# A change to a kernel

A Trainium2 kernel in Tile. Each change is traced through the code before it is run; then its result is given, and at the end why.

## The inputs

From the reference program:

~~~python
kernel_name = 'mk_gnn_resnorm_d1_gnn_r8_a28e6c'
def setup_inputs(seed: int=0):
    np.random.seed(seed)
    _w = jnp.asarray
    def _rec_inputs():
        import jax
        import jax.numpy as jnp
        _gk = jax.random.key(seed)
        x = -0.0005121 + 1.001 * jax.random.normal(jax.random.fold_in(_gk, 1), (6250, 64), jnp.float32)
        src = jax.random.randint(jax.random.fold_in(_gk, 2), (200000,), 0, 6250, jnp.int32)
        dst = jax.random.randint(jax.random.fold_in(_gk, 3), (200000,), 0, 6250, jnp.int32)
        _o = jnp.argsort(dst, stable=True)
        src = src[_o]
        dst = dst[_o]
        edge_attr_32 = 0.000196303 + 1.00016 * jax.random.normal(jax.random.fold_in(_gk, 11), (200000, 32), jnp.float32)
        edge_attr_9 = 1.05584e-05 + 1.00008 * jax.random.normal(jax.random.fold_in(_gk, 12), (200000, 9), jnp.float32)
        node_vec = 0.00452826 + 1.00397 * jax.random.normal(jax.random.fold_in(_gk, 14), (6250,), jnp.float32)
        return (x, src, dst, edge_attr_32, edge_attr_9, node_vec)
    x, src, dst, edge_attr_32, edge_attr_9, node_vec = _rec_inputs()
    def _L0_gnn_setup():
        import jax, jax.numpy as jnp
        import numpy as np
        N = 6250
        E = 100000
        F = 64
        M = 9
        D = 32
        H = 64
        AVG_DEG = E / N
        key = jax.random.key(seed)
        ks = jax.random.split(key, 14)
        features = jax.random.normal(ks[0], (N, F), jnp.float32)
        edge_index = jax.random.randint(ks[1], (2, E), 0, N)
        edge_attr = jax.random.normal(ks[2], (E, D), jnp.float32)
        edge_sh = jax.random.normal(ks[3], (E, M), jnp.float32)
        c_noise = jax.random.normal(ks[4], (N,), jnp.float32)
        W1 = jax.random.normal(ks[5], (D, H), jnp.float32) / np.sqrt(D)
        b1 = jnp.zeros((H,), jnp.float32)
        W2 = jax.random.normal(ks[6], (H, M), jnp.float32) / np.sqrt(H)
        b2 = jnp.zeros((M,), jnp.float32)
        W_tp = jax.random.normal(ks[7], (F, M, F), jnp.float32) / np.sqrt(F * M)
        Wn1 = jax.random.normal(ks[8], (1, H), jnp.float32)
        bn1 = jnp.zeros((H,), jnp.float32)
        Wn2 = jax.random.normal(ks[9], (H, 2 * F), jnp.float32) / np.sqrt(H)
        bn2 = jnp.zeros((2 * F,), jnp.float32)
        return dict(features=features, edge_index=edge_index, edge_attr=edge_attr, edge_sh=edge_sh, c_noise=c_noise, W1=W1, b1=b1, W2=W2, b2=b2, W_tp=W_tp, Wn1=Wn1, bn1=bn1, Wn2=Wn2, bn2=bn2)
    _L0_gnn_all = _L0_gnn_setup()
    _L0_gnn_in = {k: v for k, v in _L0_gnn_all.items() if k in ('W1', 'b1', 'W2', 'b2', 'W_tp', 'Wn1', 'bn1', 'Wn2', 'bn2')}
    del _L0_gnn_all
    return {'x': x, 'src': src, 'dst': dst, 'edge_attr_32': edge_attr_32, 'edge_attr_9': edge_attr_9, 'node_vec': node_vec, 'L0_gnn_W1': _L0_gnn_in['W1'], 'L0_gnn_b1': _L0_gnn_in['b1'], 'L0_gnn_W2': _L0_gnn_in['W2'], 'L0_gnn_b2': _L0_gnn_in['b2'], 'L0_gnn_W_tp': _L0_gnn_in['W_tp'], 'L0_gnn_Wn1': _L0_gnn_in['Wn1'], 'L0_gnn_bn1': _L0_gnn_in['bn1'], 'L0_gnn_Wn2': _L0_gnn_in['Wn2'], 'L0_gnn_bn2': _L0_gnn_in['bn2']}
~~~

## The kernel

This version passes the check below.

~~~python
from contextlib import ExitStack
import concourse.bass as bass
import concourse.tile as tile
from concourse import mybir
from concourse._compat import with_exitstack
F32 = mybir.dt.float32
I32 = mybir.dt.int32
F16 = mybir.dt.float16
F32R = mybir.dt.float32r
AF = mybir.ActivationFunctionType
ALU = mybir.AluOpType
AX = mybir.AxisListType
P = 128
N, F, M, D, H, E = 6250, 64, 9, 32, 64, 200000
NJ = 49
NPAD = P * NJ
NT = (E + P - 1) // P
KB = 16
NBLK = (NT + KB - 1) // KB
W = 8
WM = W * M
ZT = 8
FB = 2
AHEAD = 6
LB = 2
Q = 4
J = 7
SPG = range(7, NBLK, 6)
SPR = 22
EPS = 1e-5
KH = 8
NROW = NPAD + P
NACC = 4
def rows(ap, n):
    return bass.AP(tensor=ap.tensor, offset=ap.offset, ap=[[0, n]] + [list(s) for s in ap.ap])
def pair(q):
    return [g for g in (2 * q - 1, 2 * q) if 0 <= g < NBLK]
def picked(g):
    return Q - (3 * g % 8 < 3)
def tiles(g):
    return min(KB, NT - g * KB)
@with_exitstack
def gnn_resnorm_kernel(ctx: ExitStack, tc: tile.TileContext, x, src, dst, dst_row, ea, sh, cn,
                       w1, b1, w2, b2, wtp, wn1, bn1, wn2, bn2, out):
    nc = tc.nc
    consts = ctx.enter_context(tc.tile_pool(name="consts", bufs=1))
    dram = ctx.enter_context(tc.tile_pool(name="dram", bufs=1, space=bass.MemoryType.DRAM))
    src_i = consts.tile([P, NBLK * KB], I32)
    dst_i = consts.tile([P, NBLK * KB], I32)
    w1bd = consts.tile([P, 2 * H], F32)
    b1c = consts.tile([P, 1], F32)
    w2bd = consts.tile([P, 2, M], F32)
    b2r = consts.tile([P, M], F32)
    wtc2 = consts.tile([P, 5, F], F32)
    flag_i = consts.tile([1, 1], I32)
    gam = consts.tile([P, NJ, F], F32)
    xb = consts.tile([P, NJ, F], F32)
    eps = consts.tile([P, 1], F32)
    with ExitStack() as fast:
        loads = fast.enter_context(tc.tile_pool(name="loads", bufs=3))
        work = fast.enter_context(tc.tile_pool(name="work", bufs=2))
        gath = fast.enter_context(tc.tile_pool(name="gath", bufs=AHEAD + 1))
        keep = fast.enter_context(tc.tile_pool(name="keep", bufs=1))
        psum = fast.enter_context(tc.tile_pool(name="psum", bufs=1, space=bass.MemoryType.PSUM))
        late = fast.enter_context(tc.tile_pool(name="late", bufs=2))
        hs, hs_dma = {}, {}
        def gather(g):
            hs[g] = gath.tile([P, KB, F], F32, tag="hs", name=f"hs{g}")
            hs_dma[g] = [nc.gpsimd.indirect_dma_start(
                out=hs[g][:, t - g * KB, :], out_offset=None, in_=x,
                in_offset=bass.IndirectOffsetOnAxis(ap=src_i[:, t:t + 1], axis=0))
                for t in range(g * KB + (g in SPG), g * KB + tiles(g) - picked(g))]
        src_r = keep.tile([len(SPG), P], I32)
        def load_rows(g, e0):
            for e in range(e0, min(e0 + SPR, P), 8):
                n = min(8, min(e0 + SPR, P) - e)
                _, vs = nc.values_load_multi_w_load_instructions(
                    src_r[SPG.index(g):SPG.index(g) + 1, e:e + n], engines=[mybir.EngineType.SP],
                    min_val=0, max_val=NPAD - 1,
                    skip_runtime_bounds_check_because="src is below N, as for the gathers")
                for k in range(n):
                    nc.sync.dma_start(hs[g][e + k:e + k + 1, 0, :], x[bass.ds(vs[k], 1), :])
        ident = keep.tile([P, P], F32)
        ident2 = keep.tile([P, F], F32)
        w2p = keep.tile([P, D], F32)
        b2c = keep.tile([P, 1], F32)
        xs = [keep.tile([P, J, F, J], F32R, name=f"xs{i}") for i in range(2)]
        wi = keep.tile([P, W], F32)
        nf = keep.tile([P, 2 * P], F32)
        lo = keep.tile([P, NBLK], F32)
        nk = keep.tile([P, J], F32)
        li = keep.tile([P, J], F32)
        zt = keep.tile([P, 4, 5, KB, W], F32)
        rel = keep.tile([P, NBLK * KB], F32)
        nid = keep.tile([P, NBLK], F32)
        first_f = keep.tile([KB, NBLK], F32)
        bad = keep.tile([P, 4], F32)
        ext = keep.tile([P, 4], F32)
        C = NBLK * Q
        jl = keep.tile([P, C], F32)
        kd = dram.tile([C, P], F16, name="kd")
        cn_d = dram.tile([P, NJ], F32, name="cn_d")
        cn_v = cn_d.rearrange("p j -> (p j)")
        wn1c = keep.tile([H, 1], F32)
        bn1c = keep.tile([H, 1], F32)
        wn2a = keep.tile([H + 1, 2 * F], F32)
        ht = [keep.tile([H + 1, 4, P], F32, name=f"ht{k}") for k in range(2)]
        def setup(temp):
            for t in (w1bd, w2bd, w2p, b2c):
                nc.vector.memset(t, 0.0)
            nc.sync.dma_start(src_i[:, 0:AHEAD * KB], src[:, 0:AHEAD * KB])
            for q in range(4):
                nc.sync.dma_start(w1bd[q * D:(q + 1) * D, (q % 2) * H:(q % 2 + 1) * H], w1)
            nc.sync.dma_start(src_i[:, AHEAD * KB:], src[:, AHEAD * KB:])
            xb_r = xb.rearrange("p j f -> p (j f)")
            row_i = xb_r[0:1, 0:NBLK * KB].bitcast(I32)
            nc.scalar.dma_start(row_i, dst[0:1, :])
            first_i = temp.tile([NBLK, KB], I32)
            nc.scalar.dma_start(first_i, dst[0].rearrange("(g k) -> g k", k=KB))
            cn_j = temp.tile([NJ, P], F32)
            nc.scalar.dma_start(cn_j, cn)
            for s in range(2):
                nc.scalar.dma_start(b1c[s * H:(s + 1) * H, :], b1.unsqueeze(1))
            xk = gam.rearrange("p (h l) f -> p h (l f)", h=J)
            x_v = x.rearrange("(p h l) f -> p h (l f)", h=J, l=J)
            for h0, h1 in ((0, 2), (2, 4), (4, 7)):
                nc.scalar.dma_start(xk[:, h0:h1, :], x_v[:, h0:h1, :])
            load(0)
            for s in range(2):
                nc.sync.dma_start(w2p[s * H:(s + 1) * H, s * M:(s + 1) * M], w2)
            nc.sync.dma_start(dst_i, dst)
            lo_i = temp.tile([P, NBLK], I32)
            nc.gpsimd.iota(lo_i, pattern=[[P, NBLK // 2], [P, 2]], base=-P, channel_multiplier=0)
            n_i = temp.tile([P, 2 * P], I32)
            nc.gpsimd.iota(n_i, pattern=[[1, 2 * P]], base=0, channel_multiplier=0)
            sel_i = temp.tile([KB, P], I32)
            nc.gpsimd.iota(sel_i, pattern=[[1, P]], base=0, channel_multiplier=-W)
            p_i = temp.tile([P, 1], I32)
            nc.gpsimd.iota(p_i, pattern=[[1, 1]], base=0, channel_multiplier=1)
            nk_i = temp.tile([P, J], I32)
            nc.gpsimd.iota(nk_i, pattern=[[P, J]], base=0, channel_multiplier=1)
            for g in range(AHEAD):
                gather(g)
            one = temp.tile([1, 1], F32)
            nc.vector.memset(one, 0.0)
            one_o = temp.tile([1, 1], F32)
            nc.scalar.activation(one_o, one, AF.Silu)
            row_f = xb_r[0:1, NBLK * KB:2 * NBLK * KB]
            nc.scalar.copy(row_f, row_i)
            first_t = temp.tile([NBLK, KB], F32)
            nc.scalar.copy(first_t, first_i)
            nc.vector.tensor_copy(nf, n_i)
            pf = temp.tile([P, 1], F32)
            nc.vector.tensor_copy(pf, p_i)
            nc.vector.tensor_scalar(ident, nf[:, 0:P], pf, None, op0=ALU.is_equal)
            nc.vector.tensor_add(ident2, ident[:, 0:F], ident[:, F:P])
            zero = temp.tile([P, 1], F32)
            nc.vector.memset(zero, 0.0)
            for k in range(2):
                nc.vector.memset(ht[k][H:H + 1], 1.0)
            nc.vector.memset(wtc2[F:P, 4], 0.0)
            ones1 = temp.tile([1, P], F32)
            nc.vector.memset(ones1, 1.0)
            nc.vector.memset(eps, EPS)
            nc.vector.tensor_copy(nk, nk_i)
            nc.vector.tensor_copy(wi, n_i[:, 0:W])
            nc.vector.tensor_copy(li, n_i[:, 0:J])
            zt_r = zt.rearrange("p a c k w -> p (a c k w)")
            s_f, kp, kh, rest, t0, t1 = [zt_r[:, k * C:(k + 1) * C] for k in range(6)]
            ti = [t.bitcast(I32) for t in (t0, t1)]
            s_f = s_f.rearrange("p (g k) -> p g k", k=Q)
            nc.vector.tensor_copy(s_f[:, 0:NBLK - 1, :],
                                  src_i.rearrange("p (g k) -> p g k", k=KB)[:, 0:NBLK - 1, KB - Q:])
            nc.vector.tensor_copy(s_f[:, NBLK - 1, :], src_i[:, NT - Q:NT])
            s_f = s_f.rearrange("p g k -> p (g k)")
            nc.vector.tensor_scalar(ti[0], s_f, 2675.0, None, op0=ALU.mult)
            nc.vector.tensor_scalar(ti[0], ti[0], 17, None, op0=ALU.logical_shift_right)
            nc.vector.tensor_copy(kp, ti[0])
            nc.vector.scalar_tensor_tensor(rest, kp, -float(J * J), s_f, op0=ALU.mult, op1=ALU.add)
            nc.vector.tensor_scalar(ti[1], rest, 37.0, None, op0=ALU.mult)
            nc.vector.tensor_scalar(ti[1], ti[1], 8, None, op0=ALU.logical_shift_right)
            nc.vector.tensor_scalar(kh, ti[1], float(P), None, op0=ALU.mult)
            kf = s_f
            nc.vector.tensor_add(kf, kp, kh)
            for c0 in range(0, C, P):
                n = min(P, C - c0)
                p_kt = psum.tile([P, P], F32, tag=("s", "r")[c0 // P % 2], name=f"p_kt{c0}")
                nc.tensor.transpose(p_kt[0:n], kf[:, c0:c0 + n], ident)
                kt = t1[:, c0 // 2:c0 // 2 + P // 2].bitcast(F16)
                nc.scalar.copy(kt[0:n], p_kt[0:n])
                nc.sync.dma_start(kd[c0:c0 + n, :], kt[0:n])
            nc.vector.scalar_tensor_tensor(jl, kh, -float(J) / P, rest, op0=ALU.mult, op1=ALU.add)
            hidden(0, act=False)
            load_keys(0)
            load_keys(LB)
            for c in range(KB // 4):
                for s in range(2):
                    q = c * D + s * M
                    nc.sync.dma_start(b2c[q:q + M, :], b2.unsqueeze(1))
            rel_v = rel.rearrange("p (a b c) -> p a b c", a=2, b=2)
            dst_v = dst_i.rearrange("p (a b c) -> p a b c", a=2, b=2)
            row_v = row_f.rearrange("p (a b c) -> p a b c", a=2, b=2)
            def base(a_):
                p_b = psum.tile([P, 2, KB * P // 4], F32, tag="p1", name=f"p_b{a_}")
                for b_ in range(2):
                    nc.tensor.matmul(p_b[:, b_, 0:NBLK * KB // 4], ones1, row_v[:, a_, b_, :], start=True, stop=True)
                nc.vector.tensor_sub(rel_v[:, a_], dst_v[:, a_], p_b[:, :, 0:NBLK * KB // 4])
            nc.vector.tensor_copy(lo, lo_i)
            sel_a = temp.tile([KB, P], F32)
            nc.vector.tensor_scalar(sel_a, sel_i, -0.5, None, op0=ALU.is_gt)
            sel = temp.tile([KB, P], F32)
            nc.vector.scalar_tensor_tensor(sel, sel_i, W - 0.5, sel_a, op0=ALU.is_lt, op1=ALU.mult)
            pw_i = temp.tile([P, 1], I32)
            nc.vector.tensor_scalar(pw_i, p_i, W - 1, None, op0=ALU.bitwise_and)
            pw = temp.tile([P, 1], F32)
            nc.vector.tensor_copy(pw, pw_i)
            def ids():
                p_nid = psum.tile([P, NBLK], F32, tag="s", name="p_nid")
                nc.tensor.matmul(p_nid, sel, first_f, start=True, stop=True)
                nc.vector.scalar_tensor_tensor(nid, p_nid, pw, lo, op0=ALU.add, op1=ALU.subtract)
            def between(h):
                if h == 0:
                    p_f = psum.tile([KB, NBLK], F32, tag="s", name="p_f")
                    nc.tensor.matmul(p_f, first_t, ident[0:NBLK, 0:NBLK], start=True, stop=True)
                    nc.scalar.copy(first_f, p_f)
                elif h == 1:
                    keys(0)
                    hots(0, 0, Q)
                elif h == 3:
                    p_cn = psum.tile([P, NJ], F32, tag="s", name="p_cn")
                    nc.tensor.matmul(p_cn, cn_j, ident[0:NJ, 0:NJ], start=True, stop=True)
                    cn_s = temp.tile([P, NJ], F32)
                    nc.scalar.copy(cn_s, p_cn)
                    nc.sync.dma_start(cn_d, cn_s)
                    nc.sync.dma_start(wn1c, wn1.rearrange("o h -> h o"))
                    nc.sync.dma_start(bn1c, bn1.unsqueeze(1))
                    gate_load(0)
                    nc.sync.dma_start(wn2a[0:H, :], wn2)
                    nc.sync.dma_start(wn2a[H:H + 1, :], bn2.unsqueeze(0))
                    for q in range(2):
                        n = (M + 1 - q) // 2
                        nc.sync.dma_start(wtc2[q * F:(q + 1) * F, 0:n, :], wtp[:, q:M:2, :])
                    load(LB)
                    with nc.allow_non_contiguous_dma(reason="2048 words, once"):
                        nc.sync.dma_start(src_r, src[:, SPG[0] * KB:NBLK * KB:6 * KB].rearrange("p g -> g p"))
            for h in range(J):
                xh = gam[:, h * J:(h + 1) * J, :].rearrange("p l f -> p f l")
                xp = psum.tile([P, F, J], F32, tag="px" if h in (2, 3) else "pz", name=f"x{h}", bufs=2)
                nc.scalar.copy(xp, xh)
                nc.scalar.copy(xs[0][:, h], xh)
                nc.vector.tensor_sub(xs[1][:, h], xp, xs[0][:, h].bitcast(F32))
                if h == 1:
                    hidden_act(0)
                between(h)
            pick(0, 0)
            keys(1)
            hots(1, 0, Q)
            base(0)
            near(0)
            second(0)
            pick(0, 1)
            base(1)
            nc.vector.memset(rel[:, NT:], 0.0)
            if E % P:
                nc.vector.memset(rel[E % P:, NT - 1:NT], 0.0)
            for f in weights(0):
                f()
            ids()
            hidden(1)
            nc.scalar.copy(zt[F:P, :, 4].rearrange("p a k w -> p a (k w)"),
                           zero[F:P, :, None].to_broadcast([F, 4, P]))
            for t in range(2, Q):
                pick(0, t)
            nc.sync.dma_start(xb, x.rearrange("(j p) f -> p j f", p=P))
            for s in range(2):
                nc.sync.dma_start(w2bd[s * H:(s + 1) * H, s, :], w2)
            nc.sync.dma_start(b2r, rows(b2, P))
        def reach(k):
            if k < 2:
                nc.vector.tensor_reduce(ext[:, k:k + 1], rel, AX.X, (ALU.max, ALU.min)[k])
                return
            at = late.tile([KB, NBLK], F32, tag="at", name="at", bufs=1)
            nc.vector.tensor_sub(at, first_f, lo[0:KB])
            nc.vector.memset(bad, 0.0)
            for i, op in enumerate((ALU.max, ALU.min)):
                nc.vector.tensor_reduce(ext[0:KB, 2 + i:3 + i], at, AX.X, op)
            for i, (n, lim, op) in enumerate(((P, W - 0.5, ALU.is_gt), (P, -0.5, ALU.is_lt),
                                              (KB, 2 * P - W + 0.5, ALU.is_gt), (KB, -0.5, ALU.is_lt))):
                nc.vector.tensor_scalar(bad[0:n, i:i + 1], ext[0:n, i:i + 1], lim, None, op0=op)
            p_bad = psum.tile([1, 4], F32, tag="s", name="p_bad")
            nc.tensor.matmul(p_bad, nf[:, 1:2], bad, start=True, stop=True)
            n_bad = late.tile([1, 1], F32, tag="nb", name="n_bad", bufs=1)
            nc.vector.tensor_reduce(n_bad, p_bad, AX.X, ALU.add)
            nc.vector.tensor_copy(flag_i, n_bad)
        cb = {}
        def gate_load(j0):
            nj = min(4, NJ - j0)
            cb[j0] = loads.tile([H, 4, P], F32, tag="cb", name=f"cb{j0}", bufs=2)
            nc.sync.dma_start(cb[j0][:, :nj].rearrange("h j p -> h (j p)"), rows(cn_v[j0 * P:(j0 + nj) * P], H))
        def gate_hidden(j0):
            nj = min(4, NJ - j0)
            nc.scalar.activation(ht[j0 // 4 % 2][0:H, :nj], cb.pop(j0)[:, :nj], AF.Silu, bias=bn1c, scale=wn1c)
        def gate(j, pe):
            nc.vector.tensor_scalar(gam[:, j, :], pe[:, 0:F], 1.0, 0.25, op0=ALU.add, op1=ALU.mult)
            nc.vector.tensor_add(xb[:, j, :], xb[:, j, :], pe[:, F:2 * F])
        out_v = out.rearrange("(j p) f -> p j f", p=P)
        def finish(j0, j1, sums):
            y = late.tile([P, j1 - j0, F], F32, tag="y", name=f"y{j0}")
            finish_nodes(nc, late, eps, sums, y, gam[:, j0:j1, :], xb[:, j0:j1, :], out_v[:, j0:j1, :], j0)
        ea_t, sh_t, oh_t, kr_t, st, a, zs = {}, {}, {}, {}, {}, {}, {}
        def load(g):
            n = min(LB, NBLK - g)
            e = loads.tile([P, LB, KB * P // 4], F32, tag="ea", name=f"ea{g}")
            nc.sync.dma_start(e[:, :n, :], ea[g:g + n].rearrange("g p c -> p g c"))
            s = loads.tile([P, LB, KB, M], F32, tag="sh", name=f"sh{g}")
            nc.sync.dma_start(s[:, :n].rearrange("p g k m -> p g (k m)"), sh[g:g + n].rearrange("g p c -> p g c"))
            for i in range(n):
                ea_t[g + i] = e[:, i, :]
                sh_t[g + i] = s[:, i]
        def near(g):
            n = min(LB, NBLK - g)
            o = loads.tile([P, LB * KB, W], F32, tag="oh", name=f"oh{g}")
            nc.vector.tensor_tensor(
                o[:, :n * KB, :], rel[:, g * KB:(g + n) * KB].unsqueeze(2).to_broadcast([P, n * KB, W]),
                wi[:, None, :].to_broadcast([P, n * KB, W]), op=ALU.is_equal)
            for i in range(n):
                oh_t[g + i] = o[:, i * KB:(i + 1) * KB, :]
        def load_keys(g):
            n = min(LB, NBLK - g)
            kr = loads.tile([P, LB, Q, P], F16, tag="kr", name=f"kr{g}", bufs=2)
            nc.sync.dma_start(kr[:, 0:n].rearrange("p g t e -> p (g t e)"),
                              rows(kd[g * Q:(g + n) * Q, :].rearrange("c e -> (c e)"), P))
            for i in range(n):
                kr_t[g + i] = kr[:, i, Q - picked(g + i):, :]
        p1_t = {}
        def hidden(g, act=True):
            e = ea_t.pop(g)
            p1 = psum.tile([P, 2, KB * P // 4], F32, tag="p1", name=f"p1_{g}")
            for i in range(2):
                nc.tensor.matmul(p1[:, i, :], w1bd[i * 64:(i + 1) * 64, :], e[i * 64:(i + 1) * 64, :],
                                 start=True, stop=True)
            p1_t[g] = p1
            if act:
                hidden_act(g)
        def hidden_act(g):
            st[g] = work.tile([P, 2, KB * P // 4], F32, tag="st", name=f"st{g}")
            nc.scalar.activation(st[g], p1_t.pop(g), AF.Silu, bias=b1c)
        p2, p2s = {}, {}
        def second(g):
            s = st.pop(g)
            p2[g] = psum.tile([P, 2, 2 * P], F32, tag="s", name=f"p2_{g}")
            for c in range(KB // 4):
                nc.tensor.matmul(p2[g][c * D:(c + 1) * D, 0, :].rearrange("p (i e) -> p i e", i=2), w2p,
                                 s[:, :, c * P:(c + 1) * P], start=True, stop=True)
            p2s[g] = work.tile([P, 2 * P], F32, tag="p2s", name=f"p2s{g}")
            nc.scalar.activation(p2s[g], p2[g][:, 0, :], AF.Identity, bias=b2c)
        def weights(g):
            p, v = p2.pop(g), p2s.pop(g)
            def part(i):
                nc.tensor.transpose(p[:, 1, i * P:(i + 1) * P], v[:, i * P:(i + 1) * P], ident)
                if i == 0:
                    return
                sw = p[:, 0, 0:KB * M].rearrange("p (t m) -> p t m", m=M)
                sh = sh_t.pop(g)
                for i in range(2):
                    nc.vector.tensor_mul(
                        sw[:, 8 * i:8 * i + 8].rearrange("p (s c) m -> p s c m", s=2),
                        p[:, 1, i * P:(i + 1) * P].rearrange("p (c q) -> p c q", q=D)[:, :, 0:2 * M]
                        .rearrange("p c (s m) -> p s c m", s=2),
                        sh[:, 8 * i:8 * i + 8].rearrange("p (s c) m -> p s c m", s=2))
                a[g] = work.tile([P, KB, M, W], F32, tag="a", name=f"a{g}")
                nc.vector.tensor_mul(a[g], oh_t.pop(g)[:, :, None, :].to_broadcast([P, KB, M, W]),
                                     sw.unsqueeze(3).to_broadcast([P, KB, M, W]))
            return [lambda i=i: part(i) for i in range(2)]
        hot_k = {}
        pk_t = {}
        def keys(g):
            pk_t[g] = psum.tile([P, Q, P], F32, tag="r", name=f"pk{g}")
            nc.scalar.copy(pk_t[g][:, 0:picked(g), :], kr_t.pop(g))
        def hots(g, t0, t1):
            for t in range(t0, min(t1, picked(g))):
                hot_k[g, t] = late.tile([P, J, P], F32R, tag="hot_k", name=f"hot_k{g}_{t}", bufs=7)
                nc.vector.tensor_tensor(hot_k[g, t], pk_t[g][:, t, None, :].to_broadcast([P, J, P]),
                                        nk.unsqueeze(2).to_broadcast([P, J, P]), op=ALU.is_equal)
        def pick(g, t, other=()):
            other = [f for fs in other for f in fs]
            q = picked(g) if g < NBLK else 0
            if t >= q:
                for f in other:
                    f()
                return
            px = psum.tile([P, F, J], F32, tag="px", name=f"px{g}_{t}", bufs=2)
            for h in range(J):
                for i in range(2):
                    nc.tensor.matmul(px.rearrange("p f l -> p (f l)"), hot_k[g, t][:, h, :],
                                     xs[i][:, h].rearrange("p f l -> p (f l)"),
                                     start=(h == 0 and i == 0), stop=(h == J - 1 and i == 1))
                    if i == 1 and other:
                        other.pop(0)()
            for f in other:
                f()
            xm = late.tile([P, F, J], F32, tag="xm", name=f"xm{g}_{t}")
            c = (g + 1) * Q - q + t
            nc.vector.scalar_tensor_tensor(xm, li[:, None, :].to_broadcast([P, F, J]), jl[:, c:c + 1], px,
                                           op0=ALU.is_equal, op1=ALU.mult)
            nc.vector.tensor_reduce(hs[g][:, tiles(g) - q + t, :], xm, AX.X, ALU.add)
        def sums(g):
            z = zs[g] = zt[:, g % 4]
            if tiles(g) < KB:
                nc.vector.memset(z[:, :, tiles(g):, :], 0.0)
            return z
        def windows(g):
            nk = tiles(g)
            hsg, ag = hs.pop(g), a.pop(g)
            z = zs[g] if g in zs else sums(g)
            for k0 in range(0, nk, ZT):
                n = min(ZT, nk - k0)
                pz = psum.tile([P, ZT // 2, M, W], F32, tag="pz", name=f"pz{g}_{k0}", bufs=2)
                for k in range(n):
                    v = k % 2
                    mm = nc.tensor.matmul(pz[v * F:(v + 1) * F, k // 2].rearrange("p m w -> p (m w)"),
                                          hsg[:, k0 + k, :], ag[:, k0 + k].rearrange("p m w -> p (m w)"),
                                          start=True, stop=True)
                    if k0 + k == 0:
                        for d in hs_dma.pop(g)[(g not in SPG):]:
                            tc.add_manual_dep(mm.ins, d.ins.name, mybir.DependencyInfo(
                                mybir.DependencyClass.Sync, mybir.DependencyReason.DATA), reason="rows of the group")
                for v in range(2):
                    for h in range(2):
                        nc.scalar.copy(
                            z[h * F:(h + 1) * F, 0:5 - h, k0 + v:k0 + n:2, :].rearrange("p m k w -> p k m w"),
                            pz[v * F:(v + 1) * F, 0:(n + 1 - v) // 2, h:M:2, :])
        r, hot, carry, yt = {}, {}, {}, {}
        def halves(q, pr):
            n = len(pair(q))
            r[q] = work.tile([P, 2, 2, F], F32R, tag="r", name=f"r{q}")
            nc.scalar.copy(r[q][:, 0:n, 0], pr)
            nc.vector.tensor_sub(r[q][:, 0:n, 1], pr, r[q][:, 0:n, 0].bitcast(F32))
            for g in pair(q):
                hot[g] = work.tile([P, 2 * P], F32R, tag="c", name=f"c{g}")
                nc.vector.tensor_scalar(hot[g], nf, nid[:, g:g + 1], None, op0=ALU.is_equal)
        def project(q):
            gs = pair(q)
            pt = psum.tile([P, 2, 4 * P], F32, tag="p1", name=f"pt{q}")
            z = [zs.pop(g).rearrange("p c k w -> p c (k w)") for g in gs]
            if len(gs) == 1:
                for c in range(5):
                    nc.tensor.matmul(pt[:, 0, 0:F], z[0][:, c], wtc2[:, c, :], start=(c == 0), stop=(c == 4))
                halves(q, pt[:, 0, 0:F].unsqueeze(1))
                return []
            for c in range(5):
                for h in range(2):
                    nc.tensor.matmul(pt[h * F:(h + 1) * F, 0, 0:P], wtc2[:, c, :], z[h][:, c],
                                     start=(c == 0), stop=(c == 4))
            rt = work.tile([P, P], F32, tag="rt", name=f"rt{q}")
            nc.scalar.copy(rt, pt[:, 0, 0:P])
            def turn():
                nc.tensor.transpose(pt[:, 1, 0:P], rt, ident)
                halves(q, pt[:, 1, 0:P].rearrange("p (g f) -> p g f", g=2))
            return [lambda: None, lambda: None, turn]
        def place(q, pd):
            gs = pair(q)
            def part(k):
                nc.tensor.matmul(pd, r[q][:, k].rearrange("p s f -> p (s f)"), hot.pop(gs[k]),
                                 start=(k == 0), stop=(k == len(gs) - 1))
                if k == len(gs) - 1:
                    r.pop(q)
                    if q < NJ:
                        carry[q] = work.tile([P, P], F32, tag="carry", name=f"carry{q}")
                        nc.scalar.copy(carry[q], pd[:, P:2 * P])
                    if q > 0:
                        yt[q - 1] = work.tile([P, P], F32, tag="yt", name=f"yt{q}", bufs=3)
                        nc.vector.tensor_add(yt[q - 1], pd[:, 0:P], carry.pop(q - 1))
            return [lambda k=k: part(k) for k in range(len(gs))]
        def bring(j0, j1, py):
            def part(j):
                nc.tensor.matmul(py[:, j - j0], yt.pop(j), ident2, start=True, stop=True)
                if j == j1 - 1:
                    finish(j0, j1, py[:, 0:j1 - j0])
            return [lambda j=j: part(j) for j in range(j0, j1)]
        def nodes(i):
            ps = psum.tile([P, 4, P], F32, tag="s", name=f"ps{i}")
            parts = []
            if 0 <= i - 2 < NJ:
                def product(j=i - 2):
                    nc.tensor.matmul(ps[:, 2], ht[j // 4 % 2][:, j % 4], wn2a, start=True, stop=True)
                parts.append(product)
            if i % 2 == 0 and i >= 2:
                parts += place(i // 2 - 1, ps[:, 0:2].rearrange("p a n -> p (a n)"))
            j = (i - 5) // 2
            if i % 2 == 1 and i >= 5 and j % FB == FB - 1:
                parts += bring(j + 1 - FB, j + 1, ps[:, 3].rearrange("p (j f) -> p j f", f=F))
            if 0 <= i - 2 < NJ:
                parts.append(lambda: gate(i - 2, ps[:, 2]))
            return parts
        with tc.manual_schedule(), tc.tile_pool(name="temp", bufs=1) as temp:
            setup(temp)
            for i in range(NBLK):
                if i + AHEAD < NBLK:
                    gather(i + AHEAD)
                if i % LB == 0 and i + LB < NBLK:
                    if i > 0:
                        load(i + LB)
                    near(i + LB)
                if i % LB == 1 and i + 1 + LB < NBLK:
                    load_keys(i + 1 + LB)
                if i % 4 == 3 and i + 1 < NJ:
                    gate_load(i + 1)
                for g in SPG:
                    if 0 < g - i <= AHEAD:
                        load_rows(g, (AHEAD - g + i) * SPR)
                more = []
                if i + 2 < NBLK:
                    keys(i + 2)
                    more = [lambda: hots(i + 2, 0, 2)]
                pick(i + 1, 0, [nodes(i), more])
                if i + 2 < NBLK:
                    hots(i + 2, 2, Q)
                if 3 <= i <= 5:
                    reach(i - 3)
                if i + 2 < NBLK:
                    hidden(i + 2)
                if i + 1 < NBLK:
                    second(i + 1)
                if i < NBLK - 2:
                    windows(i)
                turn = project(i // 2) if i % 2 == 1 else []
                if i % 4 == 1 and i - 1 < NJ:
                    gate_hidden(i - 1)
                if i + 1 < NBLK:
                    pick(i + 1, 1, [weights(i + 1), turn])
                for t in range(2, Q):
                    pick(i + 1, t)
                if i == NBLK - 1:
                    for f in turn:
                        f()
                    ps = psum.tile([P, 4, P], F32, tag="s", name="ps_l")
                    for f in place(i // 2, ps[:, 0:2].rearrange("p a n -> p (a n)")):
                        f()
                    py = psum.tile([P, FB, F], F32, tag="r", name="py_l")
                    for f in bring(NJ - 3, NJ - 1, py):
                        f()
                if i >= NBLK - 2:
                    windows(i)
                if i == NBLK - 2:
                    sums(i + 1)
            project(NBLK // 2)
            ps = psum.tile([P, 4, P], F32, tag="s", name="ps_n")
            for f in place(NBLK // 2, ps[:, 0:2].rearrange("p a n -> p (a n)")):
                f()
            for f in bring(NJ - 1, NJ, psum.tile([P, 1, F], F32, tag="r", name="py_n")):
                f()
    bad_n = nc.values_load(flag_i[0:1, 0:1], min_val=0, max_val=4 * P,
                           skip_runtime_bounds_check_because="a count of at most 4 P")
    with tc.If(bad_n > 0):
        general_path(tc, dram, x, dst_row, ea, sh, src_i, dst_i, w1bd, b1c, w2bd, b2r, wtc2,
                     gam, xb, eps, out)
def finish_nodes(nc, work, eps, sums, y, gam, xb, out, tag):
    n = y.shape[1]
    nc.vector.tensor_mul(y, sums, gam)
    nc.vector.tensor_add(y, y, xb)
    mean = work.tile([P, n], F32, tag="mean", name=f"mean{tag}")
    nc.vector.tensor_reduce(mean, y, AX.X, ALU.add)
    nc.vector.tensor_scalar(mean, mean, 1.0 / F, None, op0=ALU.mult)
    nc.vector.tensor_sub(y, y, mean.unsqueeze(2).to_broadcast([P, n, F]))
    sq = work.tile([P, n, F], F32, tag="sq", name=f"sq{tag}")
    nc.vector.tensor_mul(sq, y, y)
    var = work.tile([P, n], F32, tag="var", name=f"var{tag}")
    nc.vector.tensor_reduce(var, sq, AX.X, ALU.add)
    nc.scalar.activation(var, var, AF.Sqrt, bias=eps, scale=1.0 / F)
    nc.vector.reciprocal(var, var)
    o = work.tile([P, n, F], F32, tag="o", name=f"o{tag}")
    nc.vector.tensor_mul(o, y, var.unsqueeze(2).to_broadcast([P, n, F]))
    nc.sync.dma_start(out, o)
def general_path(tc, dram, x, dst_row, ea, sh, src_i, dst_i, w1bd, b1c, w2bd, b2r, wtc,
                 gam, xb, eps, out):
    nc = tc.nc
    with ExitStack() as ctx:
        loads = ctx.enter_context(tc.tile_pool(name="g_loads", bufs=2))
        work = ctx.enter_context(tc.tile_pool(name="g_work", bufs=1))
        keep = ctx.enter_context(tc.tile_pool(name="g_keep", bufs=1))
        psum = ctx.enter_context(tc.tile_pool(name="g_psum", bufs=1, space=bass.MemoryType.PSUM))
        jp = keep.tile([P, P], I32)
        nc.gpsimd.iota(jp, pattern=[[1, P]], base=0, channel_multiplier=-1)
        before = keep.tile([P, P], F32)
        nc.vector.tensor_scalar(before, jp, 0.0, None, op0=ALU.is_lt)
        spare_i = keep.tile([P, 1], I32)
        nc.gpsimd.iota(spare_i, pattern=[[1, 1]], base=NPAD, channel_multiplier=1)
        spare = keep.tile([P, 1], F32)
        nc.vector.tensor_copy(spare, spare_i)
        dst_f = keep.tile([P, NBLK * KB], F32)
        nc.vector.tensor_copy(dst_f, dst_i)
        to_spare = keep.tile([P, NBLK * KB], F32)
        nc.vector.tensor_scalar(to_spare, dst_f, -1.0, spare, op0=ALU.mult, op1=ALU.add)
        zero = work.tile([P, NROW * F // P], F32, tag="outer", name="zero")
        nc.vector.memset(zero, 0.0)
        acc = []
        for r in range(NACC):
            a = dram.tile([NROW, F], F32, name=f"acc{r}")
            nc.scalar.dma_start(a.rearrange("(p j) f -> p (j f)", p=P), zero)
            acc.append(a)
        for b in range(NBLK):
            c0 = b * KB
            nk = min(KB, NT - c0)
            ea_t = loads.tile([P, KB * P // 4], F32, tag="ea", name=f"g_ea{b}")
            nc.sync.dma_start(ea_t, ea[b])
            sh_t = loads.tile([P, KB, M], F32, tag="sh", name=f"g_sh{b}")
            nc.sync.dma_start(sh_t, sh[b].rearrange("p (k m) -> p k m", m=M))
            db = loads.tile([P, KB, P], I32, tag="db", name=f"g_db{b}", bufs=1)
            nc.sync.dma_start(db.rearrange("p k e -> p (k e)"), rows(dst_row[b], P))
            st = []
            for i in range(2):
                p1 = psum.tile([P, KB * P // 4], F32, tag="mlp1", name=f"g_p1_{b}_{i}")
                nc.tensor.matmul(p1, w1bd[i * 64:(i + 1) * 64, :], ea_t[i * 64:(i + 1) * 64, :],
                                 start=True, stop=True)
                s = work.tile([P, KB * P // 4], F32, tag=f"st{i}", name=f"g_st{b}_{i}")
                nc.scalar.activation(s, p1, AF.Silu, bias=b1c)
                st.append(s)
            p2 = psum.tile([P, KB, M], F32, tag="mlp2", name=f"g_p2_{b}")
            for i in range(2):
                for c in range(KB // 4):
                    nc.tensor.matmul(p2.rearrange("p (i s c) m -> p i s c m", i=2, s=2)[:, i, :, c, :],
                                     st[i][:, c * P:(c + 1) * P], w2bd,
                                     start=True, stop=True)
            sw = work.tile([P, KB, M], F32, tag="sw", name=f"g_sw{b}")
            nc.vector.tensor_add(sw, p2, b2r[:, None, :].to_broadcast([P, KB, M]))
            nc.vector.tensor_mul(sw, sw, sh_t)
            same = work.tile([P, KB, P], F32, tag="same", name=f"g_same{b}")
            nc.vector.tensor_tensor(same, db, dst_i[:, c0:c0 + KB].unsqueeze(2).to_broadcast([P, KB, P]),
                                    op=ALU.is_equal)
            earlier = work.tile([P, KB, P], F32, tag="earlier", name=f"g_earlier{b}")
            nc.vector.tensor_mul(earlier, same, before[:, None, :].to_broadcast([P, KB, P]))
            cnt = work.tile([P, KB], F32, tag="cnt", name=f"g_cnt{b}")
            nc.vector.tensor_reduce(cnt, earlier, AX.X, ALU.max)
            off = work.tile([P, KB], F32, tag="off", name=f"g_off{b}")
            nc.vector.tensor_mul(off, cnt, to_spare[:, c0:c0 + KB])
            row = work.tile([P, KB], I32, tag="row", name=f"g_row{b}", bufs=2)
            nc.vector.tensor_add(row, off, dst_f[:, c0:c0 + KB])
            for h0 in range(0, nk, KH):
                i = (c0 + h0) // KH
                kh = min(KH, nk - h0)
                hsi = loads.tile([P, KH, F], F32, tag="hs", name=f"g_hs{i}")
                for k in range(kh):
                    t = c0 + h0 + k
                    nc.gpsimd.indirect_dma_start(
                        out=hsi[:, k, :], out_offset=None, in_=x,
                        in_offset=bass.IndirectOffsetOnAxis(ap=src_i[:, t:t + 1], axis=0))
                u = work.tile([P, KH, M, F], F32, tag="outer", name=f"g_u{i}")
                for k in range(0, kh, 4):
                    n = min(4, kh - k)
                    nc.vector.tensor_mul(
                        u[:, k:k + n],
                        hsi[:, k:k + n, None, :].to_broadcast([P, n, M, F]),
                        sw[:, h0 + k:h0 + k + n, :].unsqueeze(3).to_broadcast([P, n, M, F]))
                pm = psum.tile([P, KH, F], F32, tag="pm", name=f"g_pm{i}", bufs=2)
                for k in range(kh):
                    pz = psum.tile([P, 8, P], F32, tag="pz", name=f"g_pz{i}_{k}", bufs=2)
                    for c in range(4):
                        nc.tensor.matmul(pz[:, c, :], u[:, k, 2 * c:2 * c + 2, :], same[:, h0 + k, :],
                                         start=True, stop=True)
                    nc.tensor.matmul(pz[0:F, 4, :], u[:, k, M - 1, :], same[:, h0 + k, :],
                                     start=True, stop=True)
                    z = work.tile([P, 5, P], F32, tag="z", name=f"g_z{i}_{k}", bufs=2)
                    nc.scalar.copy(z[:, 0:4, :], pz[:, 0:4, :])
                    nc.vector.tensor_copy(z[0:F, 4, :], pz[0:F, 4, :])
                    for c in range(4):
                        nc.tensor.matmul(pm[:, k, :], z[:, c, :], wtc[:, c, :], start=(c == 0), stop=False)
                    nc.tensor.matmul(pm[:, k, :], z[0:F, 4, :], wtc[0:F, 4, :], start=False, stop=True)
                msg = work.tile([P, KH, F], F32, tag="msg", name=f"g_msg{i}", bufs=2)
                nc.scalar.copy(msg[:, :kh, :], pm[:, :kh, :])
                for k in range(kh):
                    nc.gpsimd.indirect_dma_start(
                        out=acc[k % NACC], in_=msg[:, k, :], in_offset=None,
                        out_offset=bass.IndirectOffsetOnAxis(ap=row[:, h0 + k:h0 + k + 1], axis=0),
                        compute_op=ALU.add)
        JC = 7
        out_v = out.rearrange("(j p) f -> p j f", p=P)
        acc_v = [a[0:NPAD, :].rearrange("(j p) f -> p j f", p=P) for a in acc]
        for j0 in range(0, NJ, JC):
            js = slice(j0, j0 + JC)
            a = [work.tile([P, JC, F], F32, tag=f"a{r}", name=f"g_a{r}_{j0}") for r in range(NACC)]
            for r in range(NACC):
                (nc.sync if r % 2 == 0 else nc.scalar).dma_start(a[r], acc_v[r][:, js, :])
            nc.vector.tensor_add(a[0], a[0], a[1])
            nc.vector.tensor_add(a[2], a[2], a[3])
            nc.vector.tensor_add(a[0], a[0], a[2])
            finish_nodes(nc, work, eps, a[0], a[0], gam[:, js, :], xb[:, js, :], out_v[:, js, :], f"g{j0}")
_INS = ['x', 'src', 'dst', 'dst_row', 'ea', 'sh', 'cn', 'w1', 'b1', 'w2', 'b2', 'wtp',
        'wn1', 'bn1', 'wn2', 'bn2']
def kernel(x, src, dst, edge_attr_32, edge_attr_9, node_vec, L0_gnn_W1, L0_gnn_b1, L0_gnn_W2,
           L0_gnn_b2, L0_gnn_W_tp, L0_gnn_Wn1, L0_gnn_bn1, L0_gnn_Wn2, L0_gnn_bn2):
    import numpy as np
    import concourse.bacc as bacc
    from concourse.bass_utils import run_bass_kernel_spmd as run
    def padded(a, n, fill=0):
        a = np.asarray(a)
        p = np.full((n,) + a.shape[1:], fill, a.dtype)
        p[:a.shape[0]] = a
        return p
    ne = NBLK * KB * P
    dst_p = padded(dst, ne, N)
    lay = {
        'x': padded(x, NPAD),
        'src': padded(src, ne).reshape(-1, P).T,
        'dst': dst_p.reshape(-1, P).T,
        'dst_row': dst_p.reshape(NBLK, KB * P),
        'ea': padded(edge_attr_32, ne).reshape(NBLK, 4, KB * P // 4, D).transpose(0, 1, 3, 2)
              .reshape(NBLK, 4 * D, KB * P // 4),
        'sh': padded(edge_attr_9, ne).reshape(NBLK, KB, P, M).transpose(0, 2, 1, 3)
              .reshape(NBLK, P, KB * M),
        'cn': padded(node_vec, NPAD).reshape(P, NJ).T,
        'w1': L0_gnn_W1, 'b1': L0_gnn_b1, 'w2': L0_gnn_W2, 'b2': L0_gnn_b2, 'wtp': L0_gnn_W_tp,
        'wn1': L0_gnn_Wn1, 'bn1': L0_gnn_bn1, 'wn2': L0_gnn_Wn2, 'bn2': L0_gnn_bn2,
    }
    nc = bacc.Bacc("TRN2", target_bir_lowering=False, num_devices=1)
    arrays, args = {}, []
    for name in _INS:
        a = np.ascontiguousarray(lay[name])
        arrays[f"in_{name}_dram"] = a
        args.append(nc.dram_tensor(f"in_{name}_dram", a.shape, mybir.dt.from_np(a.dtype),
                                   kind="ExternalInput").ap())
    args.append(nc.dram_tensor("out_dram", (NPAD, F), F32, kind="ExternalOutput").ap())
    with tile.TileContext(nc) as tc:
        gnn_resnorm_kernel(tc, *args)
    r = run(nc, [arrays], core_ids=[0])
    return r.results[0]["out_dram"][:N]
~~~

## The check

Each version is built for the chip and then run in the instruction-level simulator with its race detector on. The run must end, and the outputs must be finite and agree with the reference within bounds. A version can fail by a data race, a semaphore race, a deadlock, NaN or inf, wrong values, a read of memory that it has not written, or a refusal by the build. The simulator fills memory that was never written with NaN and refuses most reads of bytes that still belong to an earlier tile. Tile gives a tile its slot at its first write; tiles of one tag take their slots in the order in which the code first writes them, while other ready work may be reordered; a deadlock over slots is found when the kernel is built. The race detector takes semaphore waits and drains, with what follows from them, as order. Queue order serves between TensorE's matmuls and transposes, except in the row-tile case below; on another engine it does not order a compute instruction's write after an earlier compute instruction's read, whatever the distance. It also counts as data races, when nothing orders them, two engines on one PSUM bank and 32-partition quadrant, reads included; two matmuls from different row tiles of one tiling mode into one bank and quadrant; and two Pool instructions in which different Q7 cores both read or both write the same 16 partitions, the cores being counted from each operand's start partition. A wait on an engine's compute instruction covers its earlier compute instructions. Most reads of SBUF or PSUM bytes last written under another tensor's name are refused, padding included.

## Change 1, to the kernel above

~~~diff
--- before.py
+++ after.py
@@ -25,8 +25,8 @@
 LB = 2
 Q = 4
 J = 7
-SPG = range(7, NBLK, 6)
-SPR = 22
+SPG = range(7, NBLK, 5)
+SPR = 26
 EPS = 1e-5
 KH = 8
 NROW = NPAD + P
@@ -72,8 +72,8 @@
                 for t in range(g * KB + (g in SPG), g * KB + tiles(g) - picked(g))]
         src_r = keep.tile([len(SPG), P], I32)
         def load_rows(g, e0):
-            for e in range(e0, min(e0 + SPR, P), 8):
-                n = min(8, min(e0 + SPR, P) - e)
+            for e in range(e0, min(e0 + SPR, P), SPR // 2):
+                n = min(SPR // 2, min(e0 + SPR, P) - e)
                 _, vs = nc.values_load_multi_w_load_instructions(
                     src_r[SPG.index(g):SPG.index(g) + 1, e:e + n], engines=[mybir.EngineType.SP],
                     min_val=0, max_val=NPAD - 1,
@@ -242,7 +242,7 @@
                         nc.sync.dma_start(wtc2[q * F:(q + 1) * F, 0:n, :], wtp[:, q:M:2, :])
                     load(LB)
                     with nc.allow_non_contiguous_dma(reason="2048 words, once"):
-                        nc.sync.dma_start(src_r, src[:, SPG[0] * KB:NBLK * KB:6 * KB].rearrange("p g -> g p"))
+                        nc.sync.dma_start(src_r, src[:, SPG[0] * KB:NBLK * KB:5 * KB].rearrange("p g -> g p"))
             for h in range(J):
                 xh = gam[:, h * J:(h + 1) * J, :].rearrange("p l f -> p f l")
                 xp = psum.tile([P, F, J], F32, tag="px" if h in (2, 3) else "pz", name=f"x{h}", bufs=2)
@@ -304,9 +304,11 @@
             nc.vector.tensor_scalar(gam[:, j, :], pe[:, 0:F], 1.0, 0.25, op0=ALU.add, op1=ALU.mult)
             nc.vector.tensor_add(xb[:, j, :], xb[:, j, :], pe[:, F:2 * F])
         out_v = out.rearrange("(j p) f -> p j f", p=P)
+        stores = []
         def finish(j0, j1, sums):
             y = late.tile([P, j1 - j0, F], F32, tag="y", name=f"y{j0}")
-            finish_nodes(nc, late, eps, sums, y, gam[:, j0:j1, :], xb[:, j0:j1, :], out_v[:, j0:j1, :], j0)
+            o = finish_nodes(nc, late, eps, sums, y, gam[:, j0:j1, :], xb[:, j0:j1, :], j0)
+            stores.append(lambda: nc.sync.dma_start(out_v[:, j0:j1, :], o))
         ea_t, sh_t, oh_t, kr_t, st, a, zs = {}, {}, {}, {}, {}, {}, {}
         def load(g):
             n = min(LB, NBLK - g)
@@ -413,7 +415,7 @@
             nk = tiles(g)
             hsg, ag = hs.pop(g), a.pop(g)
             z = zs[g] if g in zs else sums(g)
-            for k0 in range(0, nk, ZT):
+            for k0 in reversed(range(0, nk, ZT)) if nk < KB else range(0, nk, ZT):
                 n = min(ZT, nk - k0)
                 pz = psum.tile([P, ZT // 2, M, W], F32, tag="pz", name=f"pz{g}_{k0}", bufs=2)
                 for k in range(n):
@@ -427,7 +429,7 @@
                                 mybir.DependencyClass.Sync, mybir.DependencyReason.DATA), reason="rows of the group")
                 for v in range(2):
                     for h in range(2):
-                        nc.scalar.copy(
+                        (nc.vector.tensor_copy if v and g >= NBLK - 2 else nc.scalar.copy)(
                             z[h * F:(h + 1) * F, 0:5 - h, k0 + v:k0 + n:2, :].rearrange("p m k w -> p k m w"),
                             pz[v * F:(v + 1) * F, 0:(n + 1 - v) // 2, h:M:2, :])
         r, hot, carry, yt = {}, {}, {}, {}
@@ -441,13 +443,14 @@
                 nc.vector.tensor_scalar(hot[g], nf, nid[:, g:g + 1], None, op0=ALU.is_equal)
         def project(q):
             gs = pair(q)
-            pt = psum.tile([P, 2, 4 * P], F32, tag="p1", name=f"pt{q}")
             z = [zs.pop(g).rearrange("p c k w -> p c (k w)") for g in gs]
             if len(gs) == 1:
+                pr = psum.tile([P, 1, F], F32, tag="r", name=f"pr{q}")
                 for c in range(5):
-                    nc.tensor.matmul(pt[:, 0, 0:F], z[0][:, c], wtc2[:, c, :], start=(c == 0), stop=(c == 4))
-                halves(q, pt[:, 0, 0:F].unsqueeze(1))
+                    nc.tensor.matmul(pr[:, 0], z[0][:, c], wtc2[:, c, :], start=(c == 0), stop=(c == 4))
+                halves(q, pr)
                 return []
+            pt = psum.tile([P, 2, 4 * P], F32, tag="p1", name=f"pt{q}")
             for c in range(5):
                 for h in range(2):
                     nc.tensor.matmul(pt[h * F:(h + 1) * F, 0, 0:P], wtc2[:, c, :], z[h][:, c],
@@ -458,19 +461,25 @@
                 nc.tensor.transpose(pt[:, 1, 0:P], rt, ident)
                 halves(q, pt[:, 1, 0:P].rearrange("p (g f) -> p g f", g=2))
             return [lambda: None, lambda: None, turn]
-        def place(q, pd):
+        def place(q, pd, last=None):
             gs = pair(q)
             def part(k):
                 nc.tensor.matmul(pd, r[q][:, k].rearrange("p s f -> p (s f)"), hot.pop(gs[k]),
-                                 start=(k == 0), stop=(k == len(gs) - 1))
-                if k == len(gs) - 1:
-                    r.pop(q)
-                    if q < NJ:
-                        carry[q] = work.tile([P, P], F32, tag="carry", name=f"carry{q}")
-                        nc.scalar.copy(carry[q], pd[:, P:2 * P])
-                    if q > 0:
-                        yt[q - 1] = work.tile([P, P], F32, tag="yt", name=f"yt{q}", bufs=3)
-                        nc.vector.tensor_add(yt[q - 1], pd[:, 0:P], carry.pop(q - 1))
+                                 start=(k == 0), stop=(k == len(gs) - 1 and not last))
+                if k < len(gs) - 1:
+                    return
+                r.pop(q)
+                if last:
+                    nc.tensor.matmul(pd[:, P:2 * P], r.pop(last)[:, 0].rearrange("p s f -> p (s f)"),
+                                     hot.pop(pair(last)[0])[:, 0:P], start=False, stop=True)
+                    yt[q] = work.tile([P, P], F32, tag="yt", name=f"yt{last}", bufs=3)
+                    nc.scalar.copy(yt[q], pd[:, P:2 * P])
+                else:
+                    carry[q] = work.tile([P, P], F32, tag="carry", name=f"carry{q}")
+                    nc.scalar.copy(carry[q], pd[:, P:2 * P])
+                if q > 0:
+                    yt[q - 1] = work.tile([P, P], F32, tag="yt", name=f"yt{q}", bufs=3)
+                    nc.vector.tensor_add(yt[q - 1], pd[:, 0:P], carry.pop(q - 1))
             return [lambda k=k: part(k) for k in range(len(gs))]
         def bring(j0, j1, py):
             def part(j):
@@ -498,6 +507,8 @@
             for i in range(NBLK):
                 if i + AHEAD < NBLK:
                     gather(i + AHEAD)
+                while stores:
+                    stores.pop(0)()
                 if i % LB == 0 and i + LB < NBLK:
                     if i > 0:
                         load(i + LB)
@@ -507,7 +518,7 @@
                 if i % 4 == 3 and i + 1 < NJ:
                     gate_load(i + 1)
                 for g in SPG:
-                    if 0 < g - i <= AHEAD:
+                    if 0 < g - i <= AHEAD and (AHEAD - g + i) * SPR < P:
                         load_rows(g, (AHEAD - g + i) * SPR)
                 more = []
                 if i + 2 < NBLK:
@@ -524,38 +535,33 @@
                     second(i + 1)
                 if i < NBLK - 2:
                     windows(i)
-                turn = project(i // 2) if i % 2 == 1 else []
+                turn = project(i // 2) if i % 2 == 1 and i < NBLK - 1 else []
                 if i % 4 == 1 and i - 1 < NJ:
                     gate_hidden(i - 1)
                 if i + 1 < NBLK:
                     pick(i + 1, 1, [weights(i + 1), turn])
                 for t in range(2, Q):
                     pick(i + 1, t)
-                if i == NBLK - 1:
-                    for f in turn:
-                        f()
-                    ps = psum.tile([P, 4, P], F32, tag="s", name="ps_l")
-                    for f in place(i // 2, ps[:, 0:2].rearrange("p a n -> p (a n)")):
-                        f()
-                    py = psum.tile([P, FB, F], F32, tag="r", name="py_l")
-                    for f in bring(NJ - 3, NJ - 1, py):
-                        f()
+                if i == NBLK - 2:
+                    sums(i + 1)
                 if i >= NBLK - 2:
                     windows(i)
-                if i == NBLK - 2:
-                    sums(i + 1)
+            turn = project(NBLK // 2 - 1)
             project(NBLK // 2)
-            ps = psum.tile([P, 4, P], F32, tag="s", name="ps_n")
-            for f in place(NBLK // 2, ps[:, 0:2].rearrange("p a n -> p (a n)")):
+            for f in turn:
                 f()
-            for f in bring(NJ - 1, NJ, psum.tile([P, 1, F], F32, tag="r", name="py_n")):
+            ps = psum.tile([P, 2 * P], F32, tag="s", name="ps_n")
+            py = psum.tile([P, 3, F], F32, tag="r", name="py_n")
+            for f in place(NBLK // 2 - 1, ps, NBLK // 2) + bring(NJ - 3, NJ, py):
                 f()
+            while stores:
+                stores.pop(0)()
     bad_n = nc.values_load(flag_i[0:1, 0:1], min_val=0, max_val=4 * P,
                            skip_runtime_bounds_check_because="a count of at most 4 P")
     with tc.If(bad_n > 0):
         general_path(tc, dram, x, dst_row, ea, sh, src_i, dst_i, w1bd, b1c, w2bd, b2r, wtc2,
                      gam, xb, eps, out)
-def finish_nodes(nc, work, eps, sums, y, gam, xb, out, tag):
+def finish_nodes(nc, work, eps, sums, y, gam, xb, tag):
     n = y.shape[1]
     nc.vector.tensor_mul(y, sums, gam)
     nc.vector.tensor_add(y, y, xb)
@@ -571,7 +577,7 @@
     nc.vector.reciprocal(var, var)
     o = work.tile([P, n, F], F32, tag="o", name=f"o{tag}")
     nc.vector.tensor_mul(o, y, var.unsqueeze(2).to_broadcast([P, n, F]))
-    nc.sync.dma_start(out, o)
+    return o
 def general_path(tc, dram, x, dst_row, ea, sh, src_i, dst_i, w1bd, b1c, w2bd, b2r, wtc,
                  gam, xb, eps, out):
     nc = tc.nc
@@ -684,7 +690,8 @@
             nc.vector.tensor_add(a[0], a[0], a[1])
             nc.vector.tensor_add(a[2], a[2], a[3])
             nc.vector.tensor_add(a[0], a[0], a[2])
-            finish_nodes(nc, work, eps, a[0], a[0], gam[:, js, :], xb[:, js, :], out_v[:, js, :], f"g{j0}")
+            o = finish_nodes(nc, work, eps, a[0], a[0], gam[:, js, :], xb[:, js, :], f"g{j0}")
+            nc.sync.dma_start(out_v[:, js, :], o)
 _INS = ['x', 'src', 'dst', 'dst_row', 'ea', 'sh', 'cn', 'w1', 'b1', 'w2', 'b2', 'wtp',
         'wn1', 'bn1', 'wn2', 'bn2']
 def kernel(x, src, dst, edge_attr_32, edge_attr_9, node_vec, L0_gnn_W1, L0_gnn_b1, L0_gnn_W2,
~~~

### Trace

1. The hunks, in order.
 - `SPG` steps by 5 instead of 6; `SPR` goes from 22 to 26.
 - `load_rows` loads in chunks of `SPR // 2` = 13 registers on SP.
 - The `src_r` slice steps by `5 * KB`.
 - `finish` defers its store into `stores`, which reads the `o` tile (tag "o").
 - `windows` reverses `k0` for a short block, and VectorE copies the v=1 half for g >= 96.
 - `project` with one block takes PSUM tag "r" instead of "p1".
 - `place` gains `last`, with a third matmul into `pd[:, P:2 * P]`.
 - The loop flushes `stores`, guards `load_rows`, and moves `sums`.
 - The tail is `project(48)`, `project(49)`, turn, then `place` and `bring` over three blocks.
 - `finish_nodes` returns `o`.

2. Constants: NT = 1563, NBLK = 98, tiles(97) = 11. SPG is 7, 12, ..., 97, which is 19 entries. The slice 112:1568:80 also has 19 columns, so `src_r` [19, P] is filled exactly.

3. Are all 128 rows of a group's tile 0 loaded? For g=12, i runs 6..11 and gives e0 = 0, 26, 52, 78, 104, 130. The last is cut by `< P`. At e0=104 the chunks are 13 and 11, ending at 128. For g=7, i runs 1..5. `gather(i + AHEAD)` creates hs[g] at i=g-6, before `load_rows`. The last group is 97: gathers cover tiles 1..6, rows cover tile 0, and picked(97)=4 covers 7..10. All 11 tiles have writers. Thirteen live registers replace eight, and only one group is active per trip. The printed lines show no register limit.

4. Deferred stores: each call's lambda binds its own j0, j1 and o. `bring` runs once in four trips and the flush comes on the next, so tag "o" with two buffers has its reader traced before reuse. The final flush is inside the pools. The general path issues its store itself after `finish_nodes`, and both call signatures match.

5. `windows(97)` takes k0=8, then 0. At k0=8, n=3: v=0 writes slots 8 and 10, v=1 writes 9. `sums(97)` clears 11..15 before that, in zt[:, 1], whose last reader is the projection of block 93 at i=95. The manual dependencies still attach at tile 0, ahead of the gathered tiles 1..6. Tiles 8..10 come from VectorE reduces that Tile tracks.

6. VectorE copies from PSUM: pz[64:128] is fp32, read by VectorE and written to SBUF at partition 0 or 64, with three free dimensions. ScalarE reads partitions 0..63 of the same bank, which is another pair of quadrants. The Trainium skill's PSUM page places a collision in bank and quadrant together, so the pair is clean even if it overlaps.

7. PSUM tags: s 1 bank, r 1, p1 2, px 2, pz 2, for a total of 8. pr0 at i=1 comes after hots(3, 2, Q), the last reader of pk3, and is read in `halves` before pk4 is written. At the tail, pr49 follows pk97 and is read before py_n. Each matmul in py_n is its own group, so a later start clears bits, not data.

8. Arithmetic of `place(48, ps, 49)`. lo[95] = lo[96] = 47·128 and lo[97] = 48·128. So pd holds node blocks 47 and 48, and hot[97][:, 0:P] is block 48, which is pd[:, P:2P]. Part 0 starts the bank and part 1 adds. The third matmul has start=False onto set bits and adds. yt[48] is the upper half, and yt[47] is the lower half plus carry[47] from place(47) at i=96. No matmul that writes the lower columns has stop=True; the third matmul, in the same bank, has it. The PSUM page says last_mm has no observable effect on hardware.

9. Live tiles at the tail. Tag "yt": 46, 48, 47 fit three buffers, since bring(44, 46) ran at i=95. Work tag "r": r49 and r48 fit two. Tag "c" has two buffers: hot[97] is written in project(49), then `turn` writes hot[95] and hot[96] before any of the three is read by code order. Is that a slot deadlock?

10. Follow it by engine. hot[97] and hot[95] take the two slots, and VectorE stands at hot[96]. TensorE's next instruction is part 0, `matmul(pd, r[48][:, 0], hot[95])`. It needs r48, hot[95] and ps_n. r48 is written before the hots, and bank "s" is free since weights(97). Part 0 runs, hot[95] is released, and hot[96] takes its slot. Part 1 and the third matmul follow. No engine waits on something behind itself. This holds if the slot comes from whichever is free and ready TensorE work may go ahead of a blocked VectorE write. Strict rotation, or strict global order under `manual_schedule`, would close a cycle through hot[97]. The printed lines do not include that builder code.

11. SBUF growth: y, sq and o go from 512 to 768 bytes in two buffers, +1536. The sum is near the limit, so in bytes with 32-byte padding:
 - consts 39680, loads 27008, work 27136, gath 28672;
 - keep 51712: xs 25088, zt 10240, rel 6272, ht 4096, jl 1568, nf 1024, rest 3424;
 - late 33856: hot_k 25088, xm 3584, y/sq/o 4608, rest 576;
 - temp 4608.

 The total is 212672. 224 KiB less 16 KiB leaves about 212,800, so under 200 bytes remain.

12. Remaining: the tail `bring(46, 49)` uses gam and xb blocks 46..48, gated by i=50. finish(46, 49) writes out blocks 46..48, so all 49 are stored.

13. Weighing. Values, PSUM groups, row coverage and store order close. The riskiest new access is the write of hot[96] with two "c" slots taken. It closes through part 0's read of `hot.pop(gs[0])`, which frees hot[95] first. The space margin is thin but positive. The forecast is a pass, with a build-time slot deadlock as the main alternative.

Verdict before the run: it passes the check (chance of passing: 62 in 100).

### Result

The version passed the check. It also gave the right result on a Trainium2 chip.

## Why change 1 passed

A near version deadlocked:

~~~text
DeadlockException: Deadlock detected!
Tile pt49_25438 (needed by I-25439, InstMatmult from kernel.py::450) is waiting for a slot of tag 'p1' of pool 'psum' (bufs=1); all of that tag's slots are held by pt48_25425.
If the tiles on a line above must be live at the same time, raise bufs= for their tag or give some of them another tag.
  line 729, in kernel: with tile.TileContext(nc) as tc:
~~~

From that version to this one:

~~~diff
--- before.py
+++ after.py
@@ -444,11 +444,12 @@
         def project(q):
             gs = pair(q)
-            pt = psum.tile([P, 2, 4 * P], F32, tag="p1", name=f"pt{q}")
             z = [zs.pop(g).rearrange("p c k w -> p c (k w)") for g in gs]
             if len(gs) == 1:
+                pr = psum.tile([P, 1, F], F32, tag="r", name=f"pr{q}")
                 for c in range(5):
-                    nc.tensor.matmul(pt[:, 0, 0:F], z[0][:, c], wtc2[:, c, :], start=(c == 0), stop=(c == 4))
-                halves(q, pt[:, 0, 0:F].unsqueeze(1))
+                    nc.tensor.matmul(pr[:, 0], z[0][:, c], wtc2[:, c, :], start=(c == 0), stop=(c == 4))
+                halves(q, pr)
                 return []
+            pt = psum.tile([P, 2, 4 * P], F32, tag="p1", name=f"pt{q}")
             for c in range(5):
                 for h in range(2):
~~~

The easiest place to break is the new tail. `turn = project(NBLK // 2 - 1)` fills `pt48` in the one slot of tag "p1", and its last accesses, the transpose and `halves`, sit in `turn`. `project(NBLK // 2)` is called before `for f in turn:`.

The near version put the product of `project(49)` in "p1" as well. Its message says `pt49_25438`, needed by the `InstMatmult` I-25439, waits for that slot, which `pt48_25425` holds. The transpose that would help free `pt48` comes later in code on TensorE, likely stuck behind that matmul.

Here `pr = psum.tile([P, 1, F], F32, tag="r", name=f"pr{q}")` takes another bank, and `pt` is created only after the one-block branch returns. The last `pk` tile in "r", `pk97`, is read out by `hots` at i = 95, and `pr49` is read by `halves` inside the same call, before `py_n`.

Slots and call order come from the code; that the wait for the slot held by `pt48` is a deadlock comes from the message.

Tag "c" also has three tiles for two slots, but `hot[95]` can be released by TensorE's part 0 while VectorE waits to write `hot[96]`.

The trace in hindsight. The forecast was right. Step 7 decided the changed tag: it places `pr49` after `pk97` and before `py_n`. It never says what "p1" would have done with `pt48` still live, so the real hazard is closed only by half. The recount agrees: 19 groups, 8 PSUM banks, 212672 bytes with under 200 left.

Step 10 rested on builder code that is left out, and said so; the pass settles that the three "c" tiles do not deadlock in two slots. It also settles the doubts on the 13 registers in step 3 and on the space in step 11. Step 13 ranked "c" as the main risk; the near version's run stopped at "p1".

To carry over. When a tail is reordered so that one call runs between a tile's first write and its deferred last read, check each tag with one slot that both calls write, and whether the releasing instruction sits behind the waiting one on the same engine.
